# A change to a kernel

A Trainium2 kernel in raw Bass. Each change is traced through the code before it is run; then its result is given, and at the end why.

## The inputs

From the reference program:

~~~python
kernel_name = 'mk_vit_tower_d1_tok_img768_r4_48a25b'
~~~

The reference program's inputs, by name, type and shape:

~~~text
x: float32 [64, 3, 96, 96]
L0_tok_conv_w: float32 [192, 3, 16, 16]
L0_tok_conv_b: float32 [192]
L0_tok_pos_table: float32 [1024, 192]
L0_attn_Wq: float32 [192, 192]
L0_attn_Wk: float32 [192, 192]
L0_attn_bk: float32 [192]
L0_attn_Wv: float32 [192, 192]
L0_attn_bv: float32 [192]
L0_attn_gq: float32 [192]
L0_attn_gk: float32 [192]
L0_attn_Wo: float32 [192, 192]
L0_attn_bo: float32 [192]
L0_ffn_Ws: float32 [192, 9]
L0_ffn_bs: float32 [9]
L0_ffn_W1: float32 [9, 192, 768]
L0_ffn_b1: float32 [9, 768]
L0_ffn_W2: float32 [9, 768, 192]
L0_ffn_b2: float32 [9, 192]
~~~

## The kernel

This version passes the check below. Parts that the changes do not touch are left out, as marked.

~~~python
from contextlib import ExitStack
import concourse.bass as bass
from concourse import mybir
F32 = mybir.dt.float32
I32 = mybir.dt.int32
ALU = mybir.AluOpType
ACT = mybir.ActivationFunctionType
AX = mybir.AxisListType
P = 128
IMAGES, CHANNELS, SIDE = 64, 3, 96
PATCH = 16
GRID = SIDE // PATCH
SEQ = GRID * GRID
TOKENS = IMAGES * SEQ
TILES = TOKENS // P
D = 192
DB = D - P
# ... lines 18 to 27 stand in the diff
WCOLS = DFF + FH + FC
EXPERTS = 9
EPS = 1e-5
GROUPS = (TOKENS + (EXPERTS - 1) * (P - 1)) // P
AHEAD = 10
EARLY_ROWS = 4
ROW = D + 2
STEP_IMAGES = 2
ROW_PARTS = ((0, 2), (2, 8), (8, TILES))
STEPS = IMAGES // STEP_IMAGES
BASES_FIRST = 12
PAIR_STEPS = STEPS // 2
SPREAD_LAG, SCORE_LAG, WEIGH_LAG = 6, 7, 8
MIXER_START = TILES + 2
PATCH_END = WEIGH_LAG + PAIR_STEPS
STEP_TOKENS = STEP_IMAGES * SEQ
K3 = TRIPLE * SEQ
TE = TILES * EXPERTS
POS_TABLE_SIDE = 32
# ... lines 47 to 60 stand in the diff
    with ExitStack() as ctx:
        def sb(name, cols, dt=F32):
            return ctx.enter_context(nc.sbuf_tensor(name, [P, cols], dt))
        def sem(name):
            return ctx.enter_context(nc.semaphore(name))
        bank = [ctx.enter_context(nc.psum_tensor(f"bank{i}", [P, 512], F32)) for i in range(4)]
# ... lines 67 to 72 stand in the diff
        QK = sb("QK", 4 * TOKENS)
        CST = sb("CST", NCONST)
        WO = sb("WO", 2 * D)
        WR = sb("WR", 2 * EXPERTS)
        NEGHALF = sb("NEGHALF", 2)
        LOG = sb("LOG", TE)
        KEEP1 = sb("KEEP1", TILES)
        SHARE = sb("SHARE", TILES)
        SLOT = sb("SLOT", TILES, I32)
        IDS = sb("IDS", TILES, I32)
        SLOT_ROWS = sb("SLOT_ROWS", 2 * GROUPS)
        ID = [sb(f"ID{i}", 1, I32) for i in range(2)]
        GROUP_EXPERT = sb("GROUP_EXPERT", GROUPS, I32)
        def const(name, rows=P):
            a, b = CONSTS[name]
            return CST[0:rows, a:b]
        ARENA = sb("ARENA", 5800)
# ... lines 90 to 95 left out
        PT = [cut(KC * P) for _ in range(2)]
        CW = cut(KC * D)
        WQKV = [cut(3 * D) for _ in range(2)]
        XN = [cut(D) for _ in range(2)]
        QKN = [cut(4 * P) for _ in range(2)]
        VST = [cut(D) for _ in range(2)]
        marks[0] = 0
        HT = [cut(DFF) for _ in range(2)]
# ... lines 104 to 111 left out
        RT = cut(8 * TE)
        RINGS = sb("RINGS", 3600)
        def ring(at, n):
            return [RINGS[:, at + i * n:at + (i + 1) * n] for i in range(2)]
        nk, ns = 2 * STEP_IMAGES * K3, STEP_IMAGES * TRIPLES * SEQ
        KR = ring(0, nk)
        SB = ring(2 * nk, ns)
        PR = ring(2 * (nk + ns), ns)
        W1R = ring(0, WCOLS)
        XTF = ring(4 * DFF, 2 * P)
        XT = [sb(f"XT{i}", 2 * P) for i in range(2)]
        V2 = [sb(f"V2{i}", STEP_IMAGES * D) for i in range(2)]
        VS = [sb(f"VS{i}", STEP_IMAGES * TRIPLES * DB) for i in range(2)]
        NP2 = STEP_IMAGES * TRIPLES
        MX = sb("MX", NP2)
        SM = sb("SM", NP2)
# ... lines 128 to 133 stand in the diff
        MVH = [sb(f"MVH{i}", 2) for i in range(2)]
        MVQK = [sb(f"MVQK{i}", 4) for i in range(2)]
        RSH = [sb(f"RSH{i}", 1) for i in range(2)]
        RSQK = [sb(f"RSQK{i}", 2) for i in range(2)]
        VE = sb("VE", 3)
        CB = sb("CB", D)
        SMALL = sb("SMALL", 16 * TILES)
        SMALLE = sb("SMALLE", 8 * EXPERTS)
        GCMP = sb("GCMP", GROUPS * EXPERTS)
# ... lines 143 to 146 left out
        assert 2 * P * TILES == 2 * TOKENS and (TILES - EARLY_ROWS) * ROW < 4 * DFF
# ... lines 148 to 154 left out
        gains_in = sem("gains_in")
        conv_w_in = sem("conv_w_in")
        qkv_w_in = sem("qkv_w_in")
        mixer_w_in = sem("mixer_w_in")
        expert_w_in = sem("expert_w_in")
        patch_in = [sem(f"patch_in{i}") for i in range(2)]
# ... lines 161 to 166 stand in the diff
        h_stats = sem("h_stats")
        h_aggr = sem("h_aggr")
        h_rstd = sem("h_rstd")
        xn_ready = sem("xn_ready")
# ... lines 171 to 191 left out
        denom = sem("denom")
# ... lines 193 to 201 left out
        h2_rstd = sem("h2_rstd")
        xn2_ready = sem("xn2_ready")
        xn2_saved = sem("xn2_saved")
        ffn_t_done = sem("ffn_t_done")
# ... lines 206 to 211 stand in the diff
        xn2t_saved = sem("xn2t_saved")
        y_done = sem("y_done")
        y_used = sem("y_used")
        router_done = sem("router_done")
# ... lines 216 to 239 left out
        def two_by_two(e, step, lags, tiles, after=None, counts=None, start=0, outside=0):
            counts = counts or [tiles] * len(lags)
            last = max(lags)
# ... lines 243 to 255 left out
        def one_by_one(step, lags, tiles, after=None, counts=None, start=0):
# ... lines 257 to 263 left out
        def _(sp):
            def h_rows(t0, t1):
                return slice(t0 * D, t1 * D)
            def load_rows(part):
                t0, t1 = ROW_PARTS[part]
                sp.dma_start(H[:, h_rows(t0, t1)], pos[:, h_rows(t0, t1)]).then_inc(pos_in[part], 16)
            sp.dma_start(PT[0], patches[0]).then_inc(patch_in[0], 16)
            sp.dma_start(CW, conv_w).then_inc(conv_w_in, 16)
            sp.dma_start(CB[:], conv_b).then_inc(pos_in[0], 16)
# ... lines 273 to 280 stand in the diff
                sp.dma_start(PT[par], patches[bass.ds(t, 1)].rearrange("a p n -> (a p) n")).then_inc(patch_in[par], 16)
            def store_v(t, par):
# ... lines 283 to 290 stand in the diff
            def v2_load(p, i, k):
                sp.wait_ge(v_stored[0], 16 * (i + (k + 2) // 2 + 1))
                sp.wait_ge(v_stored[1], 16 * (i + (k + 1) // 2 + 1))
                for par in range(2):
                    a = 2 * p + par
                    if k >= 1:
                        sp.wait_ge(vs_ready, a - 1)
                    for copy in range(TRIPLE):
                        sp.dma_start(V2[par][copy * SEQ:copy * SEQ + SEQ, :].rearrange("p (n d) -> p n d", n=STEP_IMAGES),
                                     v_by_image[:, bass.ds(a * STEP_IMAGES, STEP_IMAGES), :]).then_inc(v2_in[par], 16)
            def load_step(i, ks):
# ... lines 302 to 312 stand in the diff
                if kv is not None:
                    t, par, half = tile_at(i, kv)
                    store_v(t, par)
                if k2 is not None:
# ... lines 317 to 320 left out
            two_by_two(sp, load_step, (0, 4, SPREAD_LAG + 2, TILES - EXPERTS), TILES,
                       counts=(TILES, TILES, PAIR_STEPS, EXPERTS))
            sp.dma_start(B2[:], b2).then_inc(expert_w_in, 16)
            def store_base(t):
                sp.wait_ge(base_ready, t + 1)
                sp.dma_start(out[t * P:t * P + P], BASE[t % 4]).then_inc(out_stored[t % 4], 16)
            for t in range(BASES_FIRST):
                store_base(t)
            sp.wait_ge(scattered, 16 * TILES)
            for r in range(2):
                sp.dma_start(XF[r], packed[r * P:r * P + P]).then_inc(xr_in[r], 16)
            sp.dma_start(SLOT_ROWS[:, :].rearrange("p (g w) -> p g w", w=2),
# ... lines 333 to 335 left out
            def load_group(i, ks):
                n, par, half = tile_at(i, ks[0])
                sp.wait_ge(ffn_t_done, n - 1)
                sp.dma_start(XF[par], packed[bass.ds(n * P, P)]).then_inc(xr_in[par], 16)
            two_by_two(sp, load_group, (0,), GROUPS, start=2)
            for ring4 in range(4):
                sp.wait_ge(out_stored[ring4], 16 * len(range(ring4, TILES, 4)))
            for par in range(2):
                sp.wait_ge(y_added[par], 16 * len(range(par, GROUPS, 2)))
        @block.tensor
        def _(pe):
            ident = const("ident")
            def conv(i, k):
                t, par, half = tile_at(i, k)
                pe.wait_ge(patch_in[par], 16 * (half + 1))
                if k >= 1:
                    pe.wait_ge(h_added, t)
                for c in range(KC):
                    last = pe.matmul(bank[0][:, 0:D], PT[par][:, c * P:c * P + P], CW[:, c * D:c * D + D],
                                     start=c == 0, stop=c == KC - 1)
                last.then_inc(conv_done, 1)
            def transpose_tile(src, dst):
                pe.transpose(dst[:, 0:P], src[:, 0:P], ident)
                return pe.transpose(dst[0:DB, P:2 * P], src[:, P:D], ident)
            def transpose_xn(i, k):
# ... lines 361 to 365 left out
                    pe.wait_ge(qkT_copied, t - 2)
                transpose_tile(XN[par], bank[1]).then_inc(xt_transposed, 1)
            weighed, projected = [0], [0]
            def project(i, k):
# ... lines 370 to 376 stand in the diff
                x = XT[par]
                pe.matmul(bank[2][:, 0:2 * D], x[:, 0:P], WQKV[0][:, 0:2 * D], start=True, stop=False)
                pe.matmul(bank[2][:, 0:2 * D], x[0:DB + 1, P:2 * P], WQKV[1][0:DB + 1, 0:2 * D], start=False, stop=True).then_inc(qk_done, 1)
                if k >= 1:
# ... lines 381 to 383 left out
                pe.matmul(bank[3][:, 0:D], x[:, 0:P], WQKV[0][:, 2 * D:3 * D], start=True, stop=False)
                pe.matmul(bank[3][:, 0:D], x[0:DB + 1, P:2 * P], WQKV[1][0:DB + 1, 2 * D:3 * D], start=False, stop=True).then_inc(v_done, 1)
                projected[0] = t + 1
            def transpose_qk(i, k):
# ... lines 388 to 390 left out
                for j in range(4):
                    last = pe.transpose(bank[1][:, j * P:j * P + P], QKN[par][:, j * P:j * P + P], ident)
                last.then_inc(qkT_done, 1)
            def scores(p, par, k):
# ... lines 395 to 398 left out
                for c in range(2):
                    for n in range(STEP_IMAGES):
                        m, to = c * STEP_IMAGES + n, (n * 2 + c) * SEQ
                        for b in range(2):
                            rows = slice(b * DB, b * DB + TW)
                            queries = QK[rows, c * TOKENS + a * STEP_TOKENS + n * SEQ:c * TOKENS + a * STEP_TOKENS + (n + 1) * SEQ]
                            last = pe.matmul(score_banks[par][0:K3, b * 512 + to:b * 512 + to + SEQ],
                                             KR[par][rows, m * K3:(m + 1) * K3], queries, start=True, stop=True)
                last.then_inc(scores_done, 1)
            def weigh_v(p, par):
                a = 2 * p + par
                pe.wait_ge(vs_ready, a + 1)
                pe.wait_ge(v_copied, projected[0])
                if a >= 1:
                    pe.wait_ge(o_copied, a)
                weighed[0] = a + 1
                for c in range(2):
                    for n in range(STEP_IMAGES):
                        for b in range(2):
                            at = (n * TRIPLES + 2 * c + b) * DB
                            m = b * 2 * STEP_IMAGES + n * 2 + c
                            col = D + c * STEP_TOKENS + n * SEQ
                            last = pe.matmul(bank[3][b * DB:b * DB + DB, col:col + SEQ], VS[par][0:K3, at:at + DB],
                                             PR[par][0:K3, m * SEQ:(m + 1) * SEQ], start=True, stop=True)
                last.then_inc(pv_done, 1)
            def patch_step(i, ks):
                kc, kq, kp, kx, k_scores, k_weigh = ks
# ... lines 426 to 429 left out
                if k_weigh is not None:
                    weigh_v(tile_at(i, k_weigh)[0], 0)
                if kq is not None:
                    transpose_qk(i, kq)
                if k_scores is not None:
# ... lines 435 to 451 stand in the diff
                pe.matmul(bank[0][:, 0:D], o[0:OROWS, 0:P], WO[0:OROWS, 0:D], start=True, stop=False)
                pe.matmul(bank[0][:, 0:D], o[0:OROWS + 1, P:2 * P], WO[0:OROWS + 1, D:2 * D], start=False, stop=True).then_inc(w_done, 1)
            def ffn_up(n, x, w, guard):
                for c in range(FC):
                    g, at = c // (FC // 2), c % (FC // 2) * P
                    if guard and at == 0:
                        pe.wait_ge(gelu_done, 2 * n - 1 + g)
                    pe.matmul(bank[3 + g][:, at:at + P], w[:, c * P:c * P + P], x[:, 0:P],
                              start=at == 0, stop=False, skip_group_check=True)
                for c in range(FC // 2):
                    at = c * P
                    for g in range(2):
                        rows = slice(g * DB, g * DB + DB)
                        last = pe.matmul(bank[3 + g][:, at:at + P], w[rows, DFF + at:DFF + at + P], x[rows, P:2 * P],
                                         start=False, stop=True, skip_group_check=True)
                        if c == FC // 2 - 1:
                            last.then_inc(f1_done, 1)
            def ffn_down(n, par, expert, guard):
                if guard:
                    pe.wait_ge(y_used, n - 1)
                for c in range(FC):
                    if c % (FC // 2) == 0:
                        pe.wait_ge(gelu_done, 2 * n + 1 + c // (FC // 2))
                    last = pe.matmul(bank[6 + par][:, 0:D], HT[par][:, c * P:c * P + P], W2[:, bass.ds((expert * FC + c) * D, D)],
                                     start=c == 0, stop=c == FC - 1)
                last.then_inc(y_done, 1)
            def route(t, par, guard):
# ... lines 479 to 483 left out
                pe.matmul(bank[2][:, 0:EXPERTS], x[:, 0:P], WR[:, 0:EXPERTS], start=True, stop=False)
                pe.matmul(bank[2][:, 0:EXPERTS], x[0:DB + 1, P:2 * P], WR[0:DB + 1, EXPERTS:2 * EXPERTS],
                          start=False, stop=True).then_inc(router_done, 1)
            def transpose_group(i, k):
# ... lines 488 to 491 left out
                transpose_tile(XF[par], bank[5]).then_inc(ffn_t_done, 1)
            def mixer_step(i, ks):
                kw, k1, kr, kf, kh = ks
                if kf is not None:
# ... lines 496 to 502 stand in the diff
                if kw is not None:
                    project_o(i, kw)
                if kr is not None:
                    t, par, half = tile_at(i, kr)
# ... lines 507 to 515 left out
                if k1 is not None:
# ... lines 517 to 522 left out
                    transpose_tile(XR[par], bank[1]).then_inc(xt1_done, 1)
            def count_ranks(s):
                if s == TILES + 1:
                    pe.wait_ge(chosen, 1)
                    onehot = RT[:, 0:TE]
                    pe.wait_ge(h2_added, TILES)
                    pe.matmul(bank[0][:, 0:TE], const("before"), onehot, start=True, stop=True)
# ... lines 530 to 535 stand in the diff
                    weigh_v(PAIR_STEPS - 1, 1)
            pe.sem_inc(qkT_done, 2)
            pe.wait_ge(conv_w_in, 16)
            one_by_one(patch_step, (0, 4, 2, 1, SCORE_LAG, WEIGH_LAG), TILES,
                       counts=(TILES,) * 4 + (PAIR_STEPS,) * 2, after=mixer_beside)
            one_by_one(mixer_step, mixer_lags, TILES, count_ranks, start=PATCH_END - MIXER_START)
            def group_step(i, ks):
# ... lines 543 to 550 left out
                if kh is not None:
                    n, par, half = tile_at(i, kh)
                    expert = pe.value_load(GROUP_EXPERT[0:1, bass.ds(n, 1)], min_val=0, max_val=EXPERTS - 1)
                    ffn_down(TILES + n, par, expert, True)
            pe.wait_ge(groups_ready, 1)
            two_by_two(pe, group_step, (0, 1, 2), GROUPS)
        @block.scalar
        def _(act):
            def copy_xt(dst, src):
                act.activation(dst[:, 0:P], src[:, 0:P], ACT.Copy)
                return act.activation(dst[0:DB, P:2 * P], src[0:DB, P:2 * P], ACT.Copy)
            def copy_twice(dst, src):
                act.activation(dst[:, 0:P], src[:, 0:P], ACT.Copy)
                act.activation(dst[0:DB, P:2 * P], src[0:DB, P:2 * P], ACT.Copy)
                return act.activation(dst[DB:P, P:2 * P], src[0:DB, P:2 * P], ACT.Copy)
            def exp_scores(p, par, k):
                a = 2 * p + par
                act.wait_ge(s_shifted, a + 1)
                if k >= 1:
                    act.wait_ge(pv_done, a - 1)
                act.activation(PR[par][0:K3, :], SB[par][0:K3, :], ACT.Exp, scale=HD ** -0.5).then_inc(exp_done, 1)
            def copy_o(p, par):
                a = 2 * p + par
                act.wait_ge(pv_done, a + 1)
                o = QK[0:OROWS, 0:2 * TOKENS].rearrange("p (c n) -> p c n", c=2)
                act.activation(o[:, :, bass.ds(a * STEP_TOKENS, STEP_TOKENS)],
                               bank[3][0:OROWS, D:D + 2 * STEP_TOKENS].rearrange("p (c n) -> p c n", c=2),
                               ACT.Copy).then_inc(o_copied, 1)
            def patch_step(i, ks):
                kx, kv, kq, k_exp, k_o = ks
                if k_exp is not None:
                    exp_scores(tile_at(i, k_exp)[0], 0, k_exp)
                if k_o is not None:
                    copy_o(tile_at(i, k_o)[0], 0)
                if kq is not None:
                    t, par, half = tile_at(i, kq)
                    act.wait_ge(qkT_done, t + 3)
# ... lines 588 to 601 stand in the diff
                    t, par, half = tile_at(i, kx)
                    act.wait_ge(xt_transposed, t + 1)
                    if kx >= 2:
                        act.wait_ge(v_done, t - 1)
                    copy_xt(XT[par], bank[1]).then_inc(xt_copied, 1)
            def gelu(n, par, w, guard):
                for g in range(2):
# ... lines 609 to 611 left out
                    for c in range(FC // 2):
                        to = g * FH + c * P
                        bias = DFF + FH + g * (FC // 2) + c
                        last = act.activation(HT[par][:, to:to + P], bank[3 + g][:, c * P:c * P + P], ACT.Gelu,
                                              bias=w[:, bias:bias + 1])
                    last.then_inc(gelu_done, 1)
            def mixer_step(i, ks):
                ko, kx, kg = ks
                if kg is not None:
                    t, par, half = tile_at(i, kg)
                    gelu(t, par, W1[:, 0:WCOLS], kg >= 2)
                if ko is not None:
# ... lines 624 to 630 stand in the diff
                    if ko >= 2:
                        act.wait_ge(w_done, t - 1)
                    o = QK[0:OROWS, 0:2 * TOKENS].rearrange("p (c n) -> p c n", c=2)
                    act.activation(OR[par][0:OROWS, :].rearrange("p (c n) -> p c n", c=2), o[:, :, bass.ds(t * P, P)],
                                   ACT.Copy).then_inc(or_ready, 1)
                if kx is not None:
# ... lines 637 to 642 left out
                    copy_xt(XT[par], bank[1]).then_inc(xt1_copied, 1)
                    copy_twice(XN2T[:, bass.ds(t * 2 * P, 2 * P)], bank[1]).then_inc(xn2t_saved, 1)
            def exp_logits(s):
                if s == TILES + 2:
                    act.wait_ge(log_shifted, 1)
# ... lines 648 to 653 stand in the diff
                       counts=(TILES,) * 3 + (PAIR_STEPS,) * 2, after=mixer_beside)
            two_by_two(act, mixer_step, mixer_lags, TILES, exp_logits, start=PATCH_END - MIXER_START + 1)
            def copy_group(n, par):
                act.wait_ge(ffn_t_done, n + 1)
                copy_twice(XTF[par], bank[5]).then_inc(ffn_xt, 1)
# ... lines 659 to 669 left out
            two_by_two(act, group_step, (0, 1), GROUPS)
        @block.vector
        def _(dve):
            def norm(dst, src, mv, rstd):
                return dve.tensor_scalar(dst, src, mv[:, 0:1], rstd, ALU.subtract, ALU.mult)
            for par in range(2):
# ... lines 676 to 682 stand in the diff
                    p = tile_at(i, k_share)[0]
                    a = 2 * p + d
                    dve.wait_ge(exp_done, a + 1)
                    dve.reduce_sum(SM[0:K3, :], PR[d][0:K3, :].rearrange("p (m q) -> p m q", q=SEQ), axis=AX.X).then_inc(denom, 1)
                if k_max is not None:
                    b = 2 * tile_at(i, k_max)[0] + m
                    dve.wait_ge(scores_done, b + 1)
                    scored = score_banks[m][0:K3, :].rearrange("p (b n) -> p b n", b=2)[:, :, 0:ns // 2]
                    scored = scored.rearrange("p b (m q) -> p b m q", q=SEQ)
                    top = MX[0:K3, :].rearrange("p (b m) -> p b m", b=2)
                    dve.reduce_max(top, scored, axis=AX.X).then_inc(max_ready, 1)
                if k_share is not None:
                    dve.wait_ge(denom, 3 * a + 1)
                    dve.reciprocal(RC[0:K3, :], SM[0:K3, :]).then_inc(denom, 1)
                if k_max is not None:
                    dve.wait_ge(max_ready, b + 1)
                    dve.tensor_tensor(SB[m][0:K3, :].rearrange("p (b m q) -> p b m q", b=2, q=SEQ), scored,
                                      top.unsqueeze(3).to_broadcast([K3, 2, NP2 // 2, SEQ]), ALU.subtract).then_inc(s_shifted, 1)
                if k_share is not None:
# ... lines 702 to 711 stand in the diff
                    t, par, half = tile_at(i, kn)
                    dve.wait_ge(h_rstd, t + 1)
                    if kn >= 2:
                        dve.wait_ge(xt_transposed, t - 1)
                        dve.wait_ge(h_plus_xn, t - 1)
                    norm(XN[par], H[:, bass.ds(t * D, D)], MVH[par], RSH[par][:, 0:1]).then_inc(xn_ready, 1)
                if kq is not None:
# ... lines 719 to 721 left out
                    for j in range(2):
                        padded = QKN[par][:, 2 * j * P:2 * (j + 1) * P].rearrange("p (t w) -> p t w", t=TRIPLES)[:, :, 0:TW]
                        last = norm(padded, bank[2][:, j * D:j * D + D].rearrange("p (t w) -> p t w", t=TRIPLES),
                                    MVQK[par][:, 2 * j:2 * j + 2], RSQK[par][:, j:j + 1])
# ... lines 726 to 734 stand in the diff
                if kh is not None:
                    t, par, half = tile_at(i, kh)
                    if kh in (2, 4, 6, 8):
                        dve.wait_ge(h_set, t // 2 + 1)
# ... lines 739 to 741 left out
                    h = H[:, bass.ds(t * D, D)]
                    dve.tensor_tensor(h, bank[0][:, 0:D], h, ALU.add).then_inc(h_added, 1)
                    dve.wait_ge(h_added, t + 1)
                    ride(dve)
                    dve.bn_stats(STH[:, :], H[:, bass.ds(t * D, D)]).then_inc(h_stats, 1)
# ... lines 747 to 750 left out
                if ks_ is not None:
                    t, par, half = tile_at(i, ks_)
                    dve.wait_ge(qk_done, t + 1)
                    for j in range(2):
                        last = dve.bn_stats(STQK[:, 6 * j:6 * j + 6], bank[2][:, j * D:j * D + D])
                    last.then_inc(qk_stats, 1)
                    dve.wait_ge(qk_stats, t + 1)
                    ride(dve)
                    for j in range(2):
                        last = dve.bn_aggr(MVQK[par][:, 2 * j:2 * j + 2], STQK[:, 6 * j:6 * j + 6])
                    last.then_inc(qk_aggr, 1)
            def mixer_step(i, ks):
                kw, kl, kh = ks
                if kw is not None:
# ... lines 765 to 767 left out
                    dve.tensor_tensor(h, bank[0][:, 0:D], h, ALU.add).then_inc(h2_added, 1)
# ... lines 769 to 774 left out
                if kl is not None:
                    t, par, half = tile_at(i, kl)
                    dve.wait_ge(router_done, t + 1)
                    dve.tensor_copy(LOG[:, bass.ds(t * EXPERTS, EXPERTS)], bank[2][:, 0:EXPERTS]).then_inc(log_copied, 1)
                if kw is not None:
# ... lines 780 to 784 left out
                    norm(XR[par], H[:, bass.ds(t * D, D)], MVH[par], RSH[par][:, 0:1]).then_inc(xn2_ready, 1)
# ... lines 786 to 791 left out
                if kh is not None:
                    t, par, half = tile_at(i, kh)
                    dve.wait_ge(y_done, t + 1)
                    dve.tensor_tensor(COMMON[:, :, bass.ds(t * (D // 2), D // 2)],
                                      bank[6 + par][:, 0:D].rearrange("p (g n) -> p g n", g=2),
                                      B2[:, 0:D].rearrange("p (g n) -> p g n", g=2), ALU.add).then_inc(y_used, 1)
# ... lines 798 to 817 left out
            top, total, prob, inverse, is0, keep, pick = (small(n) for n in range(7))
            counts, running, before = te(4), te(5), te(6)
            def choose():
# ... lines 821 to 826 left out
                dve.tensor_tensor(by_tile(onehot), over_t(const("first")), over_e(pick), ALU.is_equal).then_inc(chosen, 1)
            def shares():
# ... lines 829 to 841 left out
                for place, t0, t1 in ((XN2_EARLY, 0, EARLY_ROWS), (XN2_LATE, EARLY_ROWS, TILES)):
                    rows = place.rearrange("p (t w) -> p t w", w=ROW)
                    dve.tensor_copy(rows[:, :, D], SHARE[:, t0:t1])
                    last = dve.tensor_copy(rows[:, :, D + 1].bitcast(I32), IDS[:, t0:t1])
                last.then_inc(rows_tagged, 1)
# ... lines 847 to 849 left out
                then(dve.tensor_tensor_scan(running, const("keep"), counts, 0.0, ALU.mult, ALU.add))
# ... lines 851 to 873 left out
            def copy_w1(n, par, guard):
# ... lines 875 to 877 left out
                dve.tensor_copy(W1R[par], W1[:, bass.ds(expert * WCOLS, WCOLS)]).then_inc(w1_copied, 1)
            def base(t):
                if t >= 4:
                    dve.wait_ge(out_stored[t % 4], 16 * (t // 4))
                dve.scalar_tensor_tensor(out=BASE[t % 4].rearrange("p (g n) -> p g n", g=2),
                                         in0=COMMON[:, :, t * (D // 2):(t + 1) * (D // 2)], scalar=KEEP1[:, t:t + 1],
                                         in1=H[:, t * D:t * D + D].rearrange("p (g n) -> p g n", g=2),
                                         op0=ALU.mult, op1=ALU.add).then_inc(base_ready, 1)
# ... lines 886 to 898 left out
            def mixer_beside(s):
                if s == MIXER_START - 1:
                    dve.wait_ge(v_done, TILES)
                    for par in range(2):
                        dve.memset(OR[par][P - 32:P, P:2 * P], 1.0).then_inc(set_up, 1)
                    dve.wait_ge(h_plus_xn, TILES)
                if s >= MIXER_START:
# ... lines 906 to 912 stand in the diff
                if kw is not None:
                    n, par, half = tile_at(i, kw)
                    copy_w1(n, par, True)
                if kh is not None:
                    n, par, half = tile_at(i, kh)
                    expert = dve.value_load(GROUP_EXPERT[0:1, bass.ds(n, 1)], min_val=0, max_val=EXPERTS - 1)
# ... lines 919 to 921 left out
                    dve.tensor_tensor(YR[par], bank[6 + par][:, 0:D], B2[:, bass.ds(expert * D, D)], ALU.add).then_inc(y_used, 1)
# ... lines 923 to 925 left out
                    dve.tensor_scalar(YR[par], YR[par], SLOT_ROWS[:, bass.ds(n * 2, 1)], None, ALU.mult).then_inc(y_scaled, 1)
            two_by_two(dve, group_step, (0, 2), GROUPS, start=2)
        @block.gpsimd
        def _(pool):
            pool.memset(NEGHALF[:, :], -0.5).then_inc(zeroed, 1)
            def add_bias(t0, t1):
                h = H[:, t0 * D:t1 * D].rearrange("p (t d) -> p t d", d=D)
                pool.tensor_tensor(h, h, CB[:, :].unsqueeze(1).to_broadcast([P, t1 - t0, D]), ALU.add).then_inc(h_set, 1)
            pool.wait_ge(pos_in[0], 32)
            add_bias(0, 2)
            def spread(p, par, k):
# ... lines 937 to 939 left out
                for c in range(2):
                    keys = QK[:, bass.ds((2 + c) * TOKENS + a * STEP_TOKENS, STEP_TOKENS)].rearrange("p (n k) -> p n k", k=SEQ)
                    shape = [P, STEP_IMAGES, TRIPLE, SEQ]
                    last = pool.tensor_tensor(KR[par][:, c * nk // 2:(c + 1) * nk // 2].rearrange("p (n h k) -> p n h k", h=TRIPLE, k=SEQ),
                                              keys.unsqueeze(2).to_broadcast(shape),
                                              GM[:, c * TRIPLE:(c + 1) * TRIPLE].unsqueeze(1).unsqueeze(3).to_broadcast(shape), ALU.mult)
                last.then_inc(kr_ready, 1)
            def share(p, par):
                a = 2 * p + par
                pool.wait_ge(denom, 3 * a + 3)
                pool.wait_ge(v2_in[par], 16 * TRIPLE * (p + 1))
                pool.tensor_tensor(VS[par][0:K3, :].rearrange("p (m w) -> p m w", w=DB)[:, :, 0:TW].rearrange("p m (h d) -> p m h d", d=HD),
                                   V2[par][0:K3, :].rearrange("p (m h d) -> p m h d", h=TRIPLE, d=HD),
                                   R2[par][0:K3, :].rearrange("p (m h) -> p m h", h=TRIPLE).unsqueeze(3).to_broadcast([K3, NP2, TRIPLE, HD]),
                                   ALU.mult).then_inc(vs_ready, 1)
# ... lines 955 to 961 left out
            def patch_step(i, ks):
# ... lines 963 to 965 left out
                if kx is not None:
# ... lines 967 to 969 left out
                    pool.tensor_tensor(h, h, XN[par], ALU.add).then_inc(h_plus_xn, 1)
# ... lines 971 to 976 left out
                if kh is not None:
# ... lines 978 to 982 left out
                    pool.tensor_scalar(VE[:, 0:1], MVH[par][:, 1:2], EPS, None, ALU.add).then_inc(ve_h, 1)
# ... lines 984 to 989 left out
                if kq is not None:
# ... lines 991 to 995 left out
                    pool.tensor_scalar(VE[:, 1:3], MVQK[par].rearrange("p (j s) -> p j s", s=2)[:, :, 1], EPS, None, ALU.add).then_inc(ve_qk, 1)
# ... lines 997 to 1006 left out
            def zero_packed():
                zeros = RINGS[:, 4 * DFF - ROW:4 * DFF]
                pool.wait_ge(o_copied, STEPS)
                pool.memset(zeros[:, 0:D + 1], 0.0).then_inc(zeroed, 1)
                pool.memset(zeros[:, D + 1:ROW].bitcast(I32), TOKENS).then_inc(zeroed, 1)
                pool.wait_ge(zeroed, 3)
                pool.dma_start(packed.rearrange("(g p) d -> p g d", p=P),
                               zeros.unsqueeze(1).to_broadcast([P, GROUPS, ROW])).then_inc(packed_zeroed, 16)
            def mixer_step(i, ks):
                kh, = ks
                if kh is not None:
# ... lines 1018 to 1022 left out
                    pool.tensor_scalar(VE[:, 0:1], MVH[par][:, 1:2], EPS, None, ALU.add).then_inc(ve_h, 1)
# ... lines 1024 to 1028 left out
                    rows = xn2_rows(t)[:, 0:D] if isinstance(t, int) else XN2_LATE[:, bass.ds((t - EARLY_ROWS) * ROW, D)]
                    pool.tensor_copy(rows, XR[par]).then_inc(xn2_saved, 1)
# ... lines 1031 to 1041 left out
            for t in range(TILES):
                pool.indirect_dma_start(packed, bass.IndirectOffsetOnAxis(ap=SLOT[:, t:t + 1], axis=0),
                                        xn2_rows(t), None,
                                        bounds_check=GROUPS * P - 1, oob_is_err=False).then_inc(scattered, 16)
            def group_step(i, ks):
# ... lines 1047 to 1050 left out
                pool.tensor_copy(ID[par][:, :], SLOT_ROWS[:, bass.ds(2 * n + 1, 1)].bitcast(I32)).then_inc(id_ready, 1)
# ... lines 1052 to 1056 left out
                pool.indirect_dma_start(out, bass.IndirectOffsetOnAxis(ap=ID[par][:, 0:1], axis=0), YR[par], None,
                                        bounds_check=TOKENS - 1, oob_is_err=False,
                                        compute_op=ALU.add).then_inc(y_added[par], 16)
# ... lines 1060 to 1062 left out
            two_by_two(pool, group_step, (0,), GROUPS)
def _consts(np):
    c = np.zeros((P, NCONST), np.float32)
    def put(name, value):
        a, b = CONSTS[name]
        c[:, a:b] = value
    put("ident", np.eye(P))
    put("before", np.triu(np.ones((P, P)), 1))
    put("ones", 1.0)
    put("first", np.arange(EXPERTS, 0, -1))
    put("thresholds", np.arange(TILES) * P)
# ... lines 1074 to 1081 stand in the diff
    at = np.searchsorted(edges, np.arange(0.0, 1.0 - 1e-06, 1.0 / GRID, dtype=np.float32), side="right")
    return (at[:, None] * POS_TABLE_SIDE + at).reshape(-1)
def kernel(**inputs):
    import numpy as np
    import concourse.bacc as _bacc
    from concourse.bass_utils import run_bass_kernel_spmd as _run
    g = {k: np.asarray(v) for k, v in inputs.items()}
    def with_row(w, b):
        return np.concatenate([w, b[None]], axis=0)
# ... lines 1091 to 1120 stand in the diff
        "ids": np.arange(TOKENS, dtype=np.int32).reshape(TILES, P).T,
    }
    arrays = {f"in_{k}": np.ascontiguousarray(v) for k, v in arrays.items()}
    nc = _bacc.Bacc("TRN2", target_bir_lowering=False, num_devices=1)
    args = [nc.dram_tensor(k, v.shape, mybir.dt.from_np(v.dtype), kind="ExternalInput").ap() for k, v in arrays.items()]
    out = nc.dram_tensor("out", (TOKENS, D), F32, kind="ExternalOutput").ap()
    vit_kernel(nc, *args, out)
    r = _run(nc, [arrays], core_ids=[0])
    return r.results[0]["out"].reshape(IMAGES, SEQ, D)
~~~

## The check

Each version is built for the chip and then run in the instruction-level simulator with its race detector on. The run must end, and the outputs must be finite and agree with the reference within bounds. A version can fail by a data race, a semaphore race, a deadlock, NaN or inf, wrong values, a read of memory that it has not written, or a refusal by the build. The simulator fills memory that was never written with NaN and refuses most reads of bytes that still belong to an earlier tile.

## Change 1, to the kernel above

~~~diff
--- before.py
+++ after.py
@@ -18,10 +18,12 @@
 PIXELS = CHANNELS * PATCH * PATCH
 KC = PIXELS // P
 HEADS, HD = 12, 16
+HEADS_A = P // HD
 TRIPLE = 3
 TRIPLES = HEADS // TRIPLE
 TW = TRIPLE * HD
 OROWS = P - HD
+CLEARED = 6
 DFF = 768
 FC = DFF // P
 FH = DFF // 2
@@ -47,14 +49,14 @@
 CONSTS = {}
 _at = 0
 for _name, _n in (("ident", P), ("before", P), ("ones", P), ("first", EXPERTS), ("thresholds", TILES),
-                  ("groups", GROUPS), ("keep", TE), ("heads", TRIPLE),
-                  ("places", TRIPLE)):
+                  ("groups", GROUPS), ("keep", TE), ("heads_a", HEADS_A), ("heads_b", HEADS - HEADS_A),
+                  ("parity", 2)):
     CONSTS[_name] = (_at, _at + _n)
     _at += _n
 NCONST = _at
 def tile_at(i, k):
     return 2 * i + k, k % 2, i + k // 2
-def vit_kernel(nc, patches, conv_w, conv_b, pos, w_qkv, w_o, gains, w_router, w1, w2, b2, consts, ids, out):
+def vit_kernel(nc, patches, conv_w, conv_b, pos, w_qkv, w_o, gq, gk, w_router, w1, w1_rest, w2, b2, consts, ids, out):
     packed = nc.dram_tensor("packed_tokens", (GROUPS * P, ROW), F32, kind="Internal").ap()
     v_dram = nc.dram_tensor("v_rows", (TOKENS, D), F32, kind="Internal").ap()
     v_by_image = v_dram.rearrange("(n k) d -> k n d", k=SEQ)
@@ -67,6 +69,7 @@
         score_banks = [ctx.enter_context(nc.psum_tensor(f"score_banks{i}", [P, 2 * 512], F32)) for i in range(2)]
         bank += [score_banks[i // 2][:, i % 2 * 512:i % 2 * 512 + 512] for i in range(4)]
         W1 = sb("W1", EXPERTS * WCOLS)
+        B1 = sb("B1", P)
         W2 = sb("W2", EXPERTS * FC * D)
         B2 = sb("B2", EXPERTS * D)
         H = sb("H", TILES * D)
@@ -128,6 +131,8 @@
         RC = sb("RC", NP2)
         R2 = [sb(f"R2{i}", TRIPLE * NP2) for i in range(2)]
         GAIN = sb("GAIN", 4)
+        HM = sb("HM", TRIPLE)
+        PM = sb("PM", TRIPLE)
         GM = sb("GM", 2 * TRIPLE)
         STH = sb("STH", 6)
         STQK = sb("STQK", 12)
@@ -161,6 +166,7 @@
         gains_ready = sem("gains_ready")
         set_up = sem("set_up")
         cleared = sem("cleared")
+        masks = sem("masks")
         h_set = sem("h_set")
         conv_done = sem("conv_done")
         h_added = sem("h_added")
@@ -206,6 +212,9 @@
         ffn_xt = sem("ffn_xt")
         f1_done = sem("f1_done")
         gelu_done = sem("gelu_done")
+        b1_in = sem("b1_in")
+        b1_turned = sem("b1_turned")
+        b1_ready = sem("b1_ready")
         w1_copied = sem("w1_copied")
         xt1_done = sem("xt1_done")
         xt1_copied = sem("xt1_copied")
@@ -273,8 +282,12 @@
             load_rows(0)
             sp.dma_start(PT[1], patches[1]).then_inc(patch_in[1], 16)
             sp.dma_start(CST[:], consts).then_inc(consts_in, 16)
-            sp.dma_start(WQKV[0], w_qkv[0:P]).then_inc(qkv_w_in, 16)
-            sp.dma_start(WQKV[1][0:DB + 1], w_qkv[P:D + 1]).then_inc(qkv_w_in, 16)
+            for rows, n in ((slice(0, P), P), (slice(P, D + 1), DB + 1)):
+                w = WQKV[rows.start // P][0:n]
+                sp.dma_start(w[:, 0:D], w_qkv[rows, 0:D]).then_inc(qkv_w_in, 16)
+                sp.dma_start(w[:, D:D + P], w_qkv[rows, D + DB:2 * D]).then_inc(qkv_w_in, 16)
+                sp.dma_start(w[:, D + P:2 * D], w_qkv[rows, D:D + DB]).then_inc(qkv_w_in, 16)
+                sp.dma_start(w[:, 2 * D:3 * D], w_qkv[rows, 2 * D:3 * D]).then_inc(qkv_w_in, 16)
             load_rows(1)
             def load_patch(t, par):
                 sp.wait_ge(conv_done, t - 1)
@@ -283,8 +296,10 @@
                 sp.wait_ge(v_copied, t + 1)
                 sp.dma_start(v_dram[bass.ds(t * P, P)], VST[par]).then_inc(v_stored[par], 16)
             def load_up(e):
-                cols = bass.ds(e * WCOLS, WCOLS)
-                sp.dma_start(W1[:, cols], w1[:, cols]).then_inc(expert_w_in, 16)
+                sp.dma_start(W1[:, bass.ds(e * WCOLS, DFF)], w1[:, bass.ds(e * DFF, DFF)]).then_inc(expert_w_in, 16)
+                for g in range(2):
+                    sp.dma_start(W1[g * DB:g * DB + DB, bass.ds(e * WCOLS + DFF, FH)],
+                                 w1_rest[0:DB, bass.ds(e * DFF + g * FH, FH)]).then_inc(expert_w_in, 16)
             def load_down(e):
                 cols = bass.ds(e * FC * D, FC * D)
                 sp.dma_start(W2[:, cols], w2[:, cols]).then_inc(expert_w_in, 16)
@@ -302,11 +317,17 @@
                 kp, kv, k2, ke = ks
                 if kp == 4:
                     load_rows(2)
-                    sp.dma_start(GAIN[:], gains).then_inc(gains_in, 16)
+                    sp.wait_ge(cleared, CLEARED)
+                    for j, g in enumerate((gq, gk)):
+                        for t in range(TRIPLES):
+                            b, c = t % 2, t // 2
+                            sp.dma_start(GAIN[b * DB:b * DB + TW, 2 * j + c:2 * j + c + 1], g[t * TW:(t + 1) * TW]).then_inc(gains_in, 16)
                 if kp == 7:
-                    for dst, src in ((WO[:], w_o), (WR[:, 0:EXPERTS], w_router[0:P]), (WR[0:DB + 1, EXPERTS:2 * EXPERTS], w_router[P:D + 1])):
+                    for dst, src in (*((WO[t % 2 * DB:t % 2 * DB + TW, t // 2 * D:t // 2 * D + D], w_o[t * TW:(t + 1) * TW]) for t in range(TRIPLES)),
+                                     (WO[OROWS:OROWS + 1, D:2 * D], w_o[D:D + 1]), (WR[:, 0:EXPERTS], w_router[0:P]), (WR[0:DB + 1, EXPERTS:2 * EXPERTS], w_router[P:D + 1])):
                         sp.dma_start(dst, src).then_inc(mixer_w_in, 16)
                     sp.dma_start(IDS[:], ids).then_inc(mixer_w_in, 16)
+                    sp.dma_start(B1[0:EXPERTS * FC, :], w1_rest[DB:DB + 1, :].rearrange("o (n p) -> (o n) p", p=P)).then_inc(b1_in, 16)
                 if kp is not None and kp >= 2:
                     t, par, half = tile_at(i, kp)
                     load_patch(t, par)
@@ -370,7 +391,7 @@
                 t, par, half = tile_at(i, k)
                 pe.wait_ge(xt_copied, t + 1)
                 if k == 0:
-                    pe.wait_ge(qkv_w_in, 32)
+                    pe.wait_ge(qkv_w_in, 128)
                     pe.wait_ge(set_up, 2)
                 if k >= 1:
                     pe.wait_ge(qk_normed, t)
@@ -435,17 +456,17 @@
                     scores(tile_at(i, k_scores)[0], 1, k_scores)
                 if kp is not None:
                     project(i, kp)
+                if k_weigh is not None and k_weigh != PAIR_STEPS - 1:
+                    weigh_v(tile_at(i, k_weigh)[0], 1)
                 if kx is not None:
                     transpose_xn(i, kx)
-                if k_weigh is not None and k_weigh != PAIR_STEPS - 1:
-                    weigh_v(tile_at(i, k_weigh)[0], 1)
             def project_o(i, k):
                 t, par, half = tile_at(i, k)
                 pe.wait_ge(or_ready, t + 1)
                 if k == 0:
-                    pe.wait_ge(mixer_w_in, 16 * 4)
+                    pe.wait_ge(mixer_w_in, 16 * 8)
                     pe.wait_ge(set_up, 4)
-                    pe.wait_ge(h_added, TILES)
+                    pe.wait_ge(b1_ready, 1)
                 if k >= 1:
                     pe.wait_ge(h2_added, t)
                 o = OR[par]
@@ -496,7 +517,7 @@
                     t, par, half = tile_at(i, kf)
                     if kf == 0:
                         pe.wait_ge(v_copied, TILES)
-                        pe.wait_ge(expert_w_in, 16 * (2 * EXPERTS + 1))
+                        pe.wait_ge(expert_w_in, 16 * (4 * EXPERTS + 1))
                         pe.wait_ge(o_copied, STEPS)
                     pe.wait_ge(xn2t_saved, t + 1)
                     ffn_up(t, XN2T[:, bass.ds(t * 2 * P, 2 * P)], W1[:, 0:WCOLS], kf >= 1)
@@ -530,6 +551,11 @@
                     pe.matmul(bank[2][:, 0:TE], const("ones"), onehot, start=True, stop=True).then_inc(ranks_done, 1)
             mixer_lags = (0, 1, 2, AHEAD, AHEAD + 1)
             def mixer_beside(s):
+                if s == TILES:
+                    pe.wait_ge(b1_in, 16)
+                    pe.wait_ge(h_added, TILES)
+                    pe.transpose(bank[0][:, 0:EXPERTS * FC], B1[0:EXPERTS * FC, :],
+                                 ident[0:EXPERTS * FC, 0:EXPERTS * FC]).then_inc(b1_turned, 1)
                 if s >= MIXER_START:
                     mixer_step(0, stages(s - MIXER_START, mixer_lags, [TILES] * 5))
                 if s == PATCH_END - 1:
@@ -588,14 +614,14 @@
                     qk = QK[:, :].rearrange("p (j n) -> p j n", j=4)
                     act.activation(qk[:, :, bass.ds(t * P, P)], bank[1][:, 0:4 * P].rearrange("p (j n) -> p j n", j=4),
                                    ACT.Copy).then_inc(qkT_copied, 1)
+                if k_exp is not None:
+                    exp_scores(tile_at(i, k_exp)[0], 1, k_exp)
                 if kv is not None:
                     t, par, half = tile_at(i, kv)
                     act.wait_ge(v_done, t + 1)
                     if kv >= 2:
                         act.wait_ge(v_stored[par], 16 * half)
                     act.activation(VST[par], bank[3][:, 0:D], ACT.Copy).then_inc(v_copied, 1)
-                if k_exp is not None:
-                    exp_scores(tile_at(i, k_exp)[0], 1, k_exp)
                 if k_o is not None:
                     copy_o(tile_at(i, k_o)[0], 1)
                 if kx is not None:
@@ -624,7 +650,6 @@
                     t, par, half = tile_at(i, ko)
                     if ko == 0:
                         act.wait_ge(v_done, TILES)
-                        act.wait_ge(set_up, 4)
                     if ko <= AHEAD:
                         last = ((t + 1) * P - 1) // STEP_TOKENS
                         act.wait_ge(o_copied, last + 1)
@@ -648,6 +673,11 @@
                     act.activation(RT[:, 3 * TE:4 * TE], RT[:, 2 * TE:3 * TE], ACT.Exp).then_inc(log_exp, 1)
             mixer_lags = (0, 2, AHEAD + 1)
             def mixer_beside(s):
+                if s == TILES:
+                    act.wait_ge(b1_turned, 1)
+                    act.activation(W1[:, :].rearrange("p (e w) -> p e w", e=EXPERTS)[:, :, DFF + FH:WCOLS],
+                                   bank[0][:, 0:EXPERTS * FC].rearrange("p (e c) -> p e c", e=EXPERTS),
+                                   ACT.Copy).then_inc(b1_ready, 1)
                 if s >= MIXER_START - 1:
                     mixer_step(0, stages(s - MIXER_START + 1, mixer_lags, [TILES] * 3))
             two_by_two(act, patch_step, (1, 2, 4, SCORE_LAG, WEIGH_LAG), TILES,
@@ -676,7 +706,9 @@
                 dve.memset(XT[par][DB:DB + 1, P:2 * P], 1.0).then_inc(set_up, 1)
                 dve.memset(QKN[par], 0.0).then_inc(cleared, 1)
                 dve.memset(VS[par][:, :], 0.0).then_inc(cleared, 1)
-            dve.wait_ge(cleared, 4)
+            for t in (GAIN, WO):
+                dve.memset(t[:, :], 0.0).then_inc(cleared, 1)
+            dve.wait_ge(cleared, CLEARED)
             dve.wait_ge(h_set, 1)
             def attention_step(i, m, k_max, d, k_share):
                 if k_share is not None:
@@ -702,10 +734,12 @@
                     dve.wait_ge(denom, 3 * a + 2)
                     if k_share >= 1:
                         dve.wait_ge(vs_ready, a - 1)
+                    if k_share == 0:
+                        dve.wait_ge(masks, 4)
                     shape = [K3, 2, NP2 // 2, TRIPLE]
                     dve.tensor_tensor(R2[d][0:K3, :].rearrange("p (m b h) -> p b m h", b=2, h=TRIPLE),
                                       RC[0:K3, :].rearrange("p (b m) -> p b m", b=2).unsqueeze(3).to_broadcast(shape),
-                                      const("places", K3).unsqueeze(1).unsqueeze(1).to_broadcast(shape), ALU.mult).then_inc(denom, 1)
+                                      PM[0:K3, :].unsqueeze(1).unsqueeze(1).to_broadcast(shape), ALU.mult).then_inc(denom, 1)
             def patch_step(i, ks):
                 kh, kn, ks_, kq, k_max, k_share = ks
                 if kn is not None:
@@ -726,9 +760,15 @@
                     last.then_inc(qk_normed, 1)
                 if kh == 4:
                     dve.wait_ge(consts_in, 16)
-                    dve.wait_ge(gains_in, 16)
+                    dve.wait_ge(gains_in, 128)
+                    heads = const("heads_a")
+                    dve.tensor_tensor(HM[:, :], heads[:, 0:TRIPLE], heads[:, DB // HD:DB // HD + TRIPLE], ALU.add).then_inc(masks, 1)
+                    dve.tensor_copy(PM[0:K3, 0:2], const("parity", K3)).then_inc(masks, 1)
+                    dve.reduce_sum(PM[0:K3, 2:3], const("parity", K3), axis=AX.X).then_inc(masks, 1)
+                    dve.wait_ge(masks, 3)
+                    dve.tensor_scalar(PM[0:K3, 2:3], PM[0:K3, 2:3], -1.0, 1.0, ALU.mult, ALU.add).then_inc(masks, 1)
                     for c in range(2):
-                        last = dve.tensor_scalar(GM[:, c * TRIPLE:(c + 1) * TRIPLE], const("heads"), GAIN[:, c:c + 1],
+                        last = dve.tensor_scalar(GM[:, c * TRIPLE:(c + 1) * TRIPLE], HM[:, :], GAIN[:, c:c + 1],
                                                  GAIN[:, 2 + c:3 + c], ALU.mult, ALU.mult)
                     last.then_inc(gains_ready, 1)
                 attention_step(i, 0, k_max, 1, k_share)
@@ -906,7 +946,7 @@
                     mixer_step(0, stages(s - MIXER_START, mixer_lags, [TILES] * 3))
             two_by_two(dve, patch_step, (0, 1, 2, 3, SCORE_LAG, WEIGH_LAG), TILES,
                        counts=(TILES,) * 4 + (PAIR_STEPS,) * 2, after=mixer_beside)
-            dve.wait_ge(mixer_w_in, 16 * 4)
+            dve.wait_ge(mixer_w_in, 16 * 8)
             two_by_two(dve, mixer_step, mixer_lags, TILES, after_routing, start=PATCH_END - MIXER_START)
             def group_step(i, ks):
                 kw, kh = ks
@@ -1074,8 +1114,9 @@
     put("groups", np.arange(GROUPS))
     put("keep", np.tile(np.arange(TILES) > 0, EXPERTS))
     row = np.arange(P)[:, None]
-    put("heads", row % DB // HD == np.arange(TRIPLE))
-    put("places", row // SEQ == np.arange(TRIPLE))
+    put("heads_a", row // HD == np.arange(HEADS_A))
+    put("heads_b", row // HD == np.arange(HEADS - HEADS_A))
+    put("parity", row // SEQ == np.arange(2))
     return c
 def _position_rows(np):
     edges = np.arange(1.0 / POS_TABLE_SIDE, 1.0, 1.0 / POS_TABLE_SIDE, dtype=np.float32)
@@ -1091,30 +1132,24 @@
     x = g["x"].reshape(IMAGES, CHANNELS, GRID, PATCH, GRID, PATCH).transpose(1, 3, 5, 0, 2, 4)
     x = x.reshape(KC, P, TILES, P).transpose(2, 1, 0, 3).reshape(TILES, P, KC * P)
     zero = np.zeros((D,), np.float32)
-    w_qkv = np.concatenate([with_row(g["L0_attn_Wq"].T, zero), with_row(g["L0_attn_Wk"].T, g["L0_attn_bk"]),
+    w_k = with_row(g["L0_attn_Wk"].T, g["L0_attn_bk"])
+    w_qkv = np.concatenate([with_row(g["L0_attn_Wq"].T, zero), w_k[:, P:D], w_k[:, 0:P],
                             with_row(g["L0_attn_Wv"].T, g["L0_attn_bv"])], axis=1)
     pos = g["L0_tok_pos_table"][_position_rows(np)]
     pos = np.tile(pos, (IMAGES, 1)).reshape(TILES, P, D).transpose(1, 0, 2).reshape(P, TILES * D)
-    def padded(w):
-        out = np.zeros((TRIPLES, DB, w.shape[1]), np.float32)
-        out[:, 0:TW] = w.reshape(TRIPLES, TW, -1)
-        return out.reshape(2, P, -1)
-    w_o = padded(g["L0_attn_Wo"].T)
-    w_o[1, OROWS] = g["L0_attn_bo"]
-    gains = np.concatenate([padded(g[n][:, None])[c] for n in ("L0_attn_gq", "L0_attn_gk") for c in range(2)], axis=1)
-    w1 = g["L0_ffn_W1"].transpose(1, 0, 2)
-    w1_rest = np.concatenate([w1[P:D, :, 0:FH], w1[P:D, :, FH:DFF]], axis=0)
-    b1 = g["L0_ffn_b1"].reshape(EXPERTS, FC, P).transpose(2, 0, 1)
+    w1 = g["L0_ffn_W1"].transpose(1, 0, 2).reshape(D, EXPERTS * DFF)
     arrays = {
         "patches": x,
         "conv_w": g["L0_tok_conv_w"].reshape(D, KC, P).transpose(2, 1, 0).reshape(P, KC * D),
         "conv_b": np.tile(g["L0_tok_conv_b"], (P, 1)),
         "pos": pos,
         "w_qkv": w_qkv,
-        "w_o": w_o.transpose(1, 0, 2).reshape(P, 2 * D),
-        "gains": gains,
+        "w_o": with_row(g["L0_attn_Wo"].T, g["L0_attn_bo"]),
+        "gq": g["L0_attn_gq"][:, None],
+        "gk": g["L0_attn_gk"][:, None],
         "w_router": with_row(g["L0_ffn_Ws"], g["L0_ffn_bs"]),
-        "w1": np.concatenate([w1[0:P], w1_rest, b1], axis=2).reshape(P, EXPERTS * WCOLS),
+        "w1": w1[0:P],
+        "w1_rest": with_row(w1[P:D], g["L0_ffn_b1"].reshape(-1)),
         "w2": g["L0_ffn_W2"].reshape(EXPERTS, FC, P, D).transpose(2, 0, 1, 3).reshape(P, EXPERTS * FC * D),
         "b2": np.tile(g["L0_ffn_b2"].reshape(1, -1), (P, 1)),
         "consts": _consts(np),
~~~

### Trace

1. Hunks in the diff's order.
- Constants: `HEADS_A` = 8, `CLEARED` = 6. The tables `heads`/`places` become `heads_a` (8), `heads_b` (4), `parity` (2). The arguments become `gq, gk, w1_rest`.
- New SBUF buffers `B1`, `HM`, `PM`. New semaphores `masks`, `b1_in`, `b1_turned`, `b1_ready`.
- SP: QKV weights come in eight DMAs, `load_up` in three, `GAIN` in eight, `WO` in five pieces, plus a `B1` load.
- PE: waits of 128, 16*8 and 16*(4*EXPERTS+1). `weigh_v(...,1)` moves before `transpose_xn`. `B1` is transposed into bank 0, and the `h_added` wait moves there.
- ACT: `exp_scores(...,1)` moves before the `VST` copy. `set_up` wait removed. Bias copy from bank 0 into `W1`.
- DVE: clears of `GAIN` and `WO`, mask building, `PM` in place of `places`, counts.
- Host: tables and weights laid out to match.

2. QKV. The host puts K columns as `w_k[:, P:D], w_k[:, 0:P]`. The device takes `w_qkv[rows, D + DB:2 * D]` (K 0..127) into D..D+P and `D:D + DB` (K 128..191) into the last 64 columns, so the order is restored. The index `rows.start // P` gives 0, then 1, with 128 and 65 rows. Eight DMAs give 128, which `pe.wait_ge(qkv_w_in, 128)` asks for.

3. Gains and WO. `cleared` gets 2 for `QKN`, 2 for `VS`, 1 for `GAIN`, 1 for `WO`: six. SP waits for 6 at kp == 4, before the GAIN DMAs and, in its own order, before the WO DMAs at kp == 7. Triple t goes to rows t%2*64.. (48 of them) and column block t//2, as `padded` did. The bias row lands on 112 of block 1, which `o[0:OROWS + 1, ...]` uses. GAIN: 2*4 DMAs = 128. Mixer: 4+1+2+1 = 8, as waited for.

4. Expert weights. W1 destination columns are e*1158, width 768, and e*1158+768, width 384 on rows g*64; the source is e*768+g*384. That matches the old concatenation. Increments: 9*3 + 9 + 1 = 37 = 4*9+1.

5. Masks. `heads[:, 0:3]` plus `heads[:, 4:7]` gives row//16 in {j, j+4}, which is row % 64 // 16 == j. `PM` columns 0 and 1 are row//36 == 0, 1; column 2 is 1 minus their sum, so 1 for rows 72..107. `dve.wait_ge(masks, 3)` orders the in-place op and the HM read; `dve.wait_ge(masks, 4)` orders the first PM read. Closed.

6. B1. 6912/128 = 54 rows, n = e*6+c, and its transpose is [p, e*6+c], the old bias layout. TILES = 18. Bank 0 is free of convolution results after `pe.wait_ge(h_added, TILES)`. `project_o` writes it after `b1_ready`. The gelu read of the bias follows `f1_done`, which PE raises after passing `b1_ready`.

7. Are the reorderings of PE and ACT compatible? Take step s of the patch phase. PE lags are kc 0, kq 4, kp 2, kx 1, scores 7, weigh 8. ACT lags are kx 1, kv 2, kq 4, exp 7, o 8.
- `exp_scores(p, 1, k)`, with a = 2p+1, waits `act.wait_ge(pv_done, a - 1)` for k >= 1, that is pv_done >= 2p.
- `weigh_v(p', 1)` brings pv_done to 2p'+2, so the wait needs `weigh_v(p-1, 1)`. With p = s-7, p-1 = s-8, which is the pair PE weighs in the same step s.

8. What does that `weigh_v` need? `pe.wait_ge(v_copied, projected[0])`. In the same PE step `project` ran earlier and set `projected[0] = t + 1` with t = s-2, so the wait is v_copied >= s-1. Only ACT's `VST` copy increments `v_copied`. Tile s-2 is copied at lag 2, in ACT step s, and now stands after `exp_scores(...,1)`.

9. By hand. Step 7: k_exp = 0, so there is no pv_done wait and no weigh. The step passes, and ACT has copied tiles 0..5: v_copied = 6.
Step 8: PE runs `weigh_v(0, 0)` with projected = 6, giving pv_done = 1. It then issues transpose_qk, scores and `project` of tile 6 (projected = 7), then `weigh_v(0, 1)`, which waits for v_copied >= 7.
ACT in step 8: exp_scores(1, 0) has a = 2 and needs pv_done >= 1, met. copy_o(0, 0) and the kq copy pass. Then `exp_scores(1, 1)` has a = 3 and needs pv_done >= 2, which only `weigh_v(0, 1)` supplies. The copy giving v_copied = 7 is behind it in ACT's program.

10. Does any line break this cycle? Before the change ACT copied V before the second exp, so v_copied reached 7 first. Moving `weigh_v` ahead of `transpose_xn` alone would not close a cycle. `projected` is no lower value, since `project` writes it just before. ACT's queue is strict FIFO and its waits hold the stream, so the later copy cannot pass. The cycle stands on every schedule: PE waits for v_copied 7, ACT for pv_done 2.

11. Removed `act.wait_ge(set_up, 4)`. DVE's `dve.memset(OR[par][P - 32:P, P:2 * P], 1.0)` covers rows 96..127, and ACT writes `OR[par][0:OROWS, :]`, rows 0..111. Rows 96..111 overlap. At ko == 0 the remaining waits are v_done and ACT's own o_copied, and `b1_turned` comes from PE after the convolutions only. For `OR[0]` no printed line orders the two writes, so a data race is there too, but only around step 19.

12. Weighing. The loads, counts, masks and bias path hold. Two faults remain: the wait cycle at step 8, certain, and the OR race at step 19, never reached. The forecast is that the kernel stops with ACT in `exp_scores(1, 1)` and PE in `weigh_v(0, 1)` each waiting for the other.

Verdict before the run: it deadlocks (chance of passing: 3 in 100).

### Result

The version deadlocked.

~~~text
DeadlockException: Deadlock detected!
simulate(): machine quiescent with 10 timeline(s) still parked — deadlock:
  Core 0: PE waits for ACT, ACT waits for PE.
  The program has branches, so an instruction said to be still to come may never run.
  Core 0: PE is stuck at I-746 (EventSemaphore, just before kernel.py:442): v_copied (Sem127) is 6 and must be >= 7. ACT I-3032 (Activation, kernel.py:624) would add 1, but comes 2 instructions after I-3029, where ACT is stuck; 5 more instructions would add to it.
  Core 0: ACT is stuck at I-3029 (Activation, kernel.py:597): pv_done (Sem148) is 1 and must be >= 2. PE I-754 (Matmult, kernel.py:442) would add 1, but comes 8 instructions after I-746, where PE is stuck; 30 more instructions would add to it.
  Core 0: PL is stuck at I-5265 (EventSemaphore, just before kernel.py:991): denom (Sem144) is 9 and must be >= 12. DVE I-3993 (TensorReduce, kernel.py:718) would add 1, but DVE is stuck at it; 50 more instructions would add to it.
  Core 0: DVE is stuck at I-3993 (TensorReduce, kernel.py:718): exp_done (Sem143) is 3 and must be >= 4. ACT I-3029 (Activation, kernel.py:597) would add 1, but ACT is stuck at it; 16 more instructions would add to it.
  Core 
~~~

## Trying a fix

Steps 9 and 10 found this: PE I-746 is `weigh_v(0, 1)` with `v_copied` 6 of 7, and ACT I-3029 is `exp_scores(1, 1)` with `pv_done` 1 of 2. The ACT reorder is undone; the PE move stays. Step 11's race needs its `set_up` wait restored.

~~~diff
--- before.py
+++ after.py
@@ -615,6 +615,4 @@
                     act.activation(qk[:, :, bass.ds(t * P, P)], bank[1][:, 0:4 * P].rearrange("p (j n) -> p j n", j=4),
                                    ACT.Copy).then_inc(qkT_copied, 1)
-                if k_exp is not None:
-                    exp_scores(tile_at(i, k_exp)[0], 1, k_exp)
                 if kv is not None:
                     t, par, half = tile_at(i, kv)
@@ -623,4 +621,6 @@
                         act.wait_ge(v_stored[par], 16 * half)
                     act.activation(VST[par], bank[3][:, 0:D], ACT.Copy).then_inc(v_copied, 1)
+                if k_exp is not None:
+                    exp_scores(tile_at(i, k_exp)[0], 1, k_exp)
                 if k_o is not None:
                     copy_o(tile_at(i, k_o)[0], 1)
@@ -651,4 +651,5 @@
                     if ko == 0:
                         act.wait_ge(v_done, TILES)
+                        act.wait_ge(set_up, 4)
                     if ko <= AHEAD:
                         last = ((t + 1) * P - 1) // STEP_TOKENS
~~~

At step 8 `project` supplies `v_done`, ACT copies tile 6 and raises `v_copied` to 7, then `weigh_v(0, 1)` raises `pv_done` to 2 and the second exp passes. The restored wait puts both `OR` memsets before the ACT writes. No count changes. The remaining risk is that left-out waits clash with the earlier `weigh_v`, or that the bias path in bank 0 hides a race; both look ordered in the printed lines. Chance of passing: 86 in 100.

The patched version passed the check.

The pass confirms that the two edits together end the deadlock and leave no race the check finds; the patched version was not run on a chip. Neither edit ran alone, so the `set_up` wait rests on step 11. The patch cures the cycle and gives up ACT's second exp ahead of the `VST` copy. By the code, `weigh_v(..., 1)` ahead of `project` would ask for `v_copied` 6 in step 8, but `project` would then wait for `o_copied` 2, which ACT raises only behind the `VST` copy that waits for `project`'s `v_done` (not run).

## Why change 1 failed

The rule comes from the code: two streams deadlock when each waits for an increment that stands behind the other's blocked wait. The kernel before the change held the same two waits and was protected by the `VST` copy's place before the second exp. The PSUM page of the Trainium skill states that the ScalarE and VectorE queues are strict FIFO and that matmuls start and complete in program order, so a chip should hang too (not run).

The trace in hindsight. Steps 7 to 10 decided it, and they hold. Recounted, the figures stand: 128 for the QKV and gain waits, 8 mixer loads, 37 expert loads, 54 bias rows, step 8 for the cycle. Step 10's remark that the PE move alone closes no cycle is borne out: the patched version keeps that move and passes.

Step 11's race on `OR[0]`, rows 96 to 111, was not reached by the failing run; the patched version restores `act.wait_ge(set_up, 4)` and does not have it. That step and step 9 lean partly on left-out lines, among them the order inside `two_by_two`. The pass fits steps 2 to 6, whose lines the patched version keeps.

To carry over. When blocks with waits are reordered inside one engine's step, list for each moved wait the instruction that raises its semaphore, then follow that producer's own waits back, to see whether they need an increment that now stands behind the moved wait.
